# A change to a kernel

A Trainium2 kernel in raw Bass. Each change is traced through the code before it is run; then its result is given, and at the end why.

## The inputs

From the reference program:

~~~python
kernel_name = 'mk_gnn_preln_d2_gnn_r8_34df1c'
~~~

The reference program's inputs, by name, type and shape:

~~~text
x: float32 [12500, 128]
src: int32 [200000]
dst: int32 [200000]
edge_attr_128: float32 [200000, 128]
edge_weight1: float32 [200000, 1]
L0_gnn_eps: float32 [1]
L0_gnn_W1: float32 [128, 128]
L0_gnn_b1: float32 [128]
L0_gnn_W2: float32 [128, 128]
L0_gnn_b2: float32 [128]
L1_gnn_gamma: float32 [128]
L1_gnn_beta: float32 [128]
L1_gnn_Wt: float32 [256, 128]
L1_gnn_bt: float32 [128]
L1_gnn_Wq: float32 [128, 128]
L1_gnn_bq: float32 [128]
L1_gnn_Wk: float32 [128, 128]
L1_gnn_bk: float32 [128]
L1_gnn_Wv: float32 [128, 128]
L1_gnn_bv: float32 [128]
~~~

## The kernel

This version passes the check below. Parts that the changes do not touch are left out, as marked.

~~~python
from contextlib import ExitStack
import numpy as np
import concourse.bass as bass
from concourse import mybir
from concourse.alu_op_type import AluOpType as ALU
F32 = mybir.dt.float32
I32 = mybir.dt.int32
BF16 = mybir.dt.bfloat16
ACT = mybir.ActivationFunctionType
AX = mybir.AxisListType
P = 128
D = 128
N = 12500
# ... lines 14 to 20 left out
NCH = -(-E // CHUNK)
# ... lines 22 to 29 left out
TILES = -(-(N + WIN) // P)
NP = TILES * P
PARTS = 4
WIDE = 96
QSPAN = SPAN - WIN + WIDE
NW = -(-(N + QSPAN) // P) * P
# ... lines 36 to 48 left out
MT = 2
MW = MT * P
STEPS = 7
assert (NCH - MID_PEEL) % 4 == 2 and 2 ** STEPS >= NCH and NCH * P == NP and NP >= MW
assert TILES % (2 * GT) == 0 and NBLK % PB == 0 and NCH % 4 == 2 and HALF <= 512
def wait(eng, sem, value):
    if isinstance(value, int) and value <= 0:
        return
    eng.wait_ge(sem, value)
def wait_alone(eng, ready, sem, value):
    if isinstance(value, int):
        wait(eng, sem, value)
# ... lines 61 to 63 left out
    eng.wait_ge(sem, value)
def engine_loop(eng, start, end):
    return eng.bass.Fori(start, end, engines=[eng.engine], hint_back_edge=True, head_slot={eng.engine: 0})
class Chunk:
    def __init__(self, base, n):
# ... lines 69 to 72 left out
        self.last = base is None and n == NCH - 1
        self.at = n if base is None else None
# ... lines 75 to 98 left out
def build_gnn(nc, a):
    with ExitStack() as ctx:
        def sb(name, shape, dt=F32):
            return ctx.enter_context(nc.sbuf_tensor(name, shape, dt))
        h0 = nc.dram_tensor("h0_rows", [NP, D], F32, kind="Internal").ap()
        res = nc.dram_tensor("residual_rows", [NP, D], F32, kind="Internal").ap()
        arow = nc.dram_tensor("source_rows", [NP, D], F32, kind="Internal").ap()
        qk = nc.dram_tensor("qk_cols", [D, NW], F32, kind="Internal").ap()
        ck = nc.dram_tensor("qk_bias_cols", [1, NW], F32, kind="Internal").ap()
        fades = nc.dram_tensor("fades", [2, SPAN], F32, kind="Internal").ap()
        first = nc.dram_tensor("first_starts", [1, NBLK + NCH], F32, kind="Internal").ap()
        g = {
            "acc": sb("acc", [P, NW]),
            "ident": sb("ident", [P, P]),
            "ones": sb("ones", [P, P]),
            "iota": sb("iota", [P, WIN]),
            "dst": sb("dst", [P, NBLK, SUB]),
            "rel": sb("rel", [P, NBLK, SUB]),
            "start": sb("start", [1, NBLK + NCH]),
            "span": sb("span", [1, 1], I32),
            "spots": [sb("spots_first", [1, NCH]), sb("spots_later", [1, NCH])],
            "spot": sb("spot", [1, NCH]),
            "pos": sb("pos", [1, NCH], I32),
            "idx0": sb("idx0", [P, COLS], I32),
            "rows_init": sb("rows_init", [33, 1]),
            "ln_eps": sb("ln_eps", [P, 1]),
            "eps1": sb("eps1", [P, 1]),
            "spare": sb("spare", [1, 1]),
# ... lines 127 to 133 stand in the diff
            g["rows"] = rows
            attention_sweeps(nc, a, g, arow, qk, ck, fades, first, res, span)
class Stage:
    def __init__(self, nc, ctx, name):
        self.nc, self.ctx, self.name, self.sems = nc, ctx, name, []
    def sb(self, name, shape, dt=F32):
        return self.ctx.enter_context(self.nc.sbuf_tensor(f"{self.name}_{name}", shape, dt))
    def two(self, name, shape, dt=F32):
        return [self.sb(f"{name}{j}", shape, dt) for j in range(2)]
    def ps(self, name, shape=(P, 512)):
        return self.ctx.enter_context(self.nc.psum_tensor(f"{self.name}_{name}", list(shape), F32))
    def sem(self, name):
        s = self.ctx.enter_context(self.nc.semaphore(f"{self.name}_{name}"))
        self.sems.append(s)
        return s
    def sem2(self, name):
        return [self.sem(f"{name}_{j}") for j in range(2)]
    def renew(self):
        self.nc.gpsimd.dma_reset()
        self.done()
    def done(self):
        numbers = sorted(s.num for s in self.sems)
        at = 0
        while at < len(numbers):
            end = at
            while end + 1 < len(numbers) and numbers[end + 1] == numbers[end] + 1:
                end += 1
            self.nc.sync.sem_clear(range(numbers[at], numbers[end] + 1))
            at = end + 1
        self.nc.all_engine_barrier()
def head(nc, a, g, first, qk, ck, raw0, raw1, idx, weights):
    with ExitStack() as ctx:
        st = Stage(nc, ctx, "head")
# ... lines 167 to 173 stand in the diff
        by_block = st.sb("by_block", [PB, KB, BLOCK], I32)
        by_edge = st.sb("by_edge", [P, NBLK, SUB], I32)
        low, high = st.sb("low_p", [PB, KB]), st.sb("high_p", [PB, KB])
        low_row, high_row, wide = (st.sb(x, [1, NBLK]) for x in ("low_row", "high_row", "wide"))
        chunk_low, latest = st.sb("chunk_low", [1, NCH]), st.sb("latest", [1, NCH])
        steps_i, steps = st.sb("steps_i", [1, NCH], I32), st.sb("steps", [1, NCH])
        ahead, falls = st.sb("ahead", [1, NCH]), st.sb("falls", [1, NCH])
        lag = [st.sb(f"lag{k}", [1, 2 ** STEPS + NCH]) for k in range(2)]
        three, reach, again = st.sb("three", [1, 3]), st.sb("reach", [1, 1]), st.sb("again", [1, 1])
        widest = st.sb("widest", [1, 1])
        steps_ready, lagged, judged = st.sem("steps_ready"), st.sem("lagged"), st.sem("judged")
        start = g["start"]
        low_ps, high_ps = st.ps("low_ps", (P, 1024)), st.ps("high_ps", (P, 1024))
        dst_in, blocks_in = st.sem("dst_in"), st.sem("blocks_in")
        low_ready, high_ready, low_turned = st.sem("low_ready"), st.sem("high_ready"), st.sem("low_turned")
        high_turned, copied, chunks_ready = st.sem("high_turned"), st.sem("copied"), st.sem("chunks_ready")
        latest_ready, start_ready, tables_ready = st.sem("latest_ready"), st.sem("start_ready"), st.sem("tables_ready")
        by_chunk = lambda x: x.rearrange("p (c b) -> p c b", b=BPC)
        ctx.callback(st.done)
        block = ctx.enter_context(nc.Block())
        @block.sync
        def _(sp):
            sp.dma_start(g["idx0"][:, :], a["src_chunks"][0:1].rearrange("a p k -> p (a k)")).then_inc(idx_in, 16)
            sp.dma_start(by_block[:, :, :], a["dst_blocks"].rearrange("(k p) e -> p k e", p=PB)).then_inc(blocks_in, 16)
            sp.dma_start(idx[1][:, :], a["src_chunks"][1]).then_inc(idx1_in, 16)
            sp.dma_start(by_edge[:, :, :], a["dst_cols"].rearrange("p (b s) -> p b s", s=SUB)).then_inc(dst_in, 16)
            sp.dma_start(g["eps1"][:, :], a["eps"].to_broadcast([P, 1])).then_inc(eps_in, 16)
            for tile, rows in weights:
                sp.dma_start(tile[:, :], rows).then_inc(g["weights_in"], 16)
# ... lines 203 to 213 stand in the diff
            gp.memset(g["ident"][:, :], 0.0).then_inc(zeroed, 1)
            gp.iota(iota_i[:, :], pattern=[[1, WIN]], base=0, channel_multiplier=0).then_inc(iota_ready, 1)
            gp.iota(tiles_i[:, :], pattern=[[P, NCH]], base=0, channel_multiplier=0).then_inc(iota_ready, 1)
            gp.iota(steps_i[:, :], pattern=[[MW, NCH]], base=0, channel_multiplier=0).then_inc(steps_ready, 1)
            gp.wait_ge(zeroed, 1)
            gp.affine_select(out=g["ident"][:, :], in_=g["ident"][:, :], compare_op=ALU.not_equal, fill=1.0,
                             base=0, pattern=[[-1, P]], channel_multiplier=1).then_inc(identity_ready, 1)
            gp.wait_ge(identity_ready, 1)
            gp.wait_ge(idx_in, 16)
            gather_chunk(gp, g["idx0"], a["x"], raw0, g["raw0_in"])
            gp.wait_ge(idx1_in, 16)
            gather_chunk(gp, idx[1], a["x"], raw1, g["raw1_in"], cols=range(AHEAD))
        @block.scalar
        def _(act):
            act.wait_ge(ones_ready, 1)
            act.activation(g["acc"][:, :], g["ones"][:, 0:1].to_broadcast([P, NW]), ACT.Copy, scale=0.0).then_inc(acc_ready, 1)
            act.wait_ge(acc_ready, 1)
        @block.vector
        def _(v):
            v.memset(zero[:, :], 0.0).then_inc(zero_ready, 1)
            v.memset(g["ones"][:, :], 1.0).then_inc(ones_ready, 1)
            v.memset(g["ln_eps"][:, :], LN_EPS).then_inc(init_ready, 1)
            v.memset(g["rows_init"][:, :], 0.0).then_inc(init_ready, 1)
            v.wait_ge(init_ready, 2)
            v.memset(g["rows_init"][0:1, :], -BIG).then_inc(init_ready, 1)
            v.wait_ge(iota_ready, 2)
            v.tensor_copy(g["iota"][:, :], iota_i[:, :]).then_inc(float_ready, 1)
            v.tensor_scalar(g["spots"][1][:, :], tiles_i[:, :], float(NP - MW), None, ALU.min).then_inc(float_ready, 1)
# ... lines 242 to 267 left out
            v.tensor_scalar(ahead[0:1, 0:NCH - 1], lows[0:1, 1:NCH], float(-MW), 0.0, ALU.add, ALU.max).then_inc(judged, 1)
            v.memset(ahead[0:1, NCH - 1:NCH], float(NP - MW)).then_inc(judged, 1)
# ... lines 270 to 288 left out
            v.tensor_scalar(three[0:1, 2:3], g["spots"][0][0:1, NCH - 1:NCH], -1.0, float(NP - MW),
# ... lines 290 to 299 left out
            v.wait_ge(init_ready, 3)
        @block.tensor
        def _(pe):
            pe.wait_ge(identity_ready, 1)
            def turn(column, out, ready, turned):
                pe.wait_ge(ready, 1)
                for k in range(KB):
                    at = 512 * (k // 4) + PB * (k % 4)
                    mm = pe.matmul(out[0:1, at:at + PB], column[:, k:k + 1], g["ident"][0:PB, 0:PB], start=True, stop=True)
                mm.then_inc(turned, 1)
            turn(low, low_ps, low_ready, low_turned)
            turn(high, high_ps, high_ready, high_turned)
# ... lines 312 to 336 left out
def spot(eng, reg, g, c):
    eng.load([reg], g["pos"][0:1, bass.ds(c, 1)])
    return eng.snap(reg, min_val=0, max_val=NP - MW)
def onehot_op(v, g, out, c, op=ALU.is_equal):
    rel = g["rel"][:, bass.ds(c * BPC, BPC), :].rearrange("p b s -> p (b s)")
    return v.tensor_tensor(out[:, :, :], g["iota"][:, :].unsqueeze(1).to_broadcast([P, COLS, WIN]),
                           rel.unsqueeze(2).to_broadcast([P, COLS, WIN]), op)
def load_bases(eng, regs, g, c):
    eng.load(regs, g["base"][0:1, bass.ds(c * BPC, BPC)])
def load_span(eng, reg, g, c):
    eng.load([reg], g["base"][0:1, bass.ds(NBLK + c, 1)])
def load_offsets(eng, regs, g, c):
    eng.load(regs, g["offset"][0:1, bass.ds(c * BPC, BPC)])
# ... lines 350 to 353 left out
def moment_buffers(st, g, name, tiles=MT):
    return {"stats": st.sb(name + "_stats", [P, tiles, 6]), "mv": st.sb(name + "_mv", [P, tiles, 2]),
            **{k: st.sb(f"{name}_{k}", [P, tiles]) for k in ("std", "rstd", "shift")}}
def moment_sems(st, name):
    return {k: st.sem(f"{name}_{k}") for k in ("stats", "means", "std", "rstd", "shift")}
# ... lines 359 to 378 left out
def gather_chunk(gp, idx, rows, out, done, op=ALU.bypass, cols=range(COLS)):
    for k in cols:
        gp.indirect_dma_start(out=out[:, k, :], out_offset=None, in_=rows[:, :], compute_op=op,
                              in_offset=bass.IndirectOffsetOnAxis(ap=idx[:, k:k + 1], axis=0)).then_inc(done, 16)
def gin_sweeps(nc, a, g, h0, first, res, arow, qk, ck):
    with ExitStack() as ctx:
        st = Stage(nc, ctx, "gin")
# ... lines 386 to 393 left out
        head(nc, a, g, first, qk, ck, raw0, raw1, idx, weights)
# ... lines 395 to 397 left out
        h0n, zT = st.sb("n_h0", [P, MT, D]), st.sb("n_zT", [P, MW])
# ... lines 399 to 401 left out
        x, r, A = st.two("x", [P, MT, D]), st.two("r", [P, MT, D]), st.two("A", [P, MT, D])
        u, hT, q = st.sb("n_u", [P, MW]), st.sb("n_hT", [P, MW]), st.sb("n_q", [P, MW])
        y, x1, h2, hn = (st.sb("n_" + k, [P, MT, D]) for k in ("y", "x1", "h2", "hn"))
        kq, cq = st.two("kq", [P, MW]), st.two("cq", [1, MW])
        m1, m2 = moment_buffers(st, g, "m1"), moment_buffers(st, g, "m2")
        zeros = st.sb("zeros", [1, SPAN], BF16)
        sums = [st.ps(f"sums{j}") for j in range(2)]
        uy_bank, ta_bank, qk_bank, c_bank = (st.ps(k) for k in ("uy_bank", "ta_bank", "qk_bank", "c_bank"))
        u_ps, y_ps = uy_bank[:, 0:MW], uy_bank[:, MW:2 * MW]
        t_ps, a_ps = ta_bank[:, 0:MW], ta_bank[:, MW:2 * MW]
        q_ps, k_ps, c_ps = qk_bank[:, 0:MW], qk_bank[:, MW:2 * MW], c_bank[0:1, 0:MW]
        z_ps = c_bank[:, MW:2 * MW]
        bank = [qk_bank, c_bank]
        capped = hs[3][0:1, :, :].rearrange("p k d -> p (k d)")[:, 0:NBLK + NCH]
        w = {"capped": st.sem("w_capped"), "tables": st.sem("w_tables"), "spread": st.sem("w_spread")}
        held, lists_again = st.sem("held"), st.sem("lists_again")
        idx_in, gathered = ([st.sem(f"{k}_{n}") for n in range(4)] for k in ("idx_in", "gathered"))
        x_in, r_out, a_out, q_out = st.sem2("x_in"), st.sem2("r_out"), st.sem2("a_out"), st.sem2("q_out")
        hot_ready, sums_ready, added = st.sem("hot_ready"), st.sem("sums_ready"), st.sem("added")
        s1, s2 = moment_sems(st, "s1"), moment_sems(st, "s2")
        xg_in, h_out = ([st.sem(f"{x}_{u}") for u in range(4)] for x in ("xg_in", "h_out"))
        sg, sr, s0 = moment_sems(st, "sg"), moment_sems(st, "sr"), moment_sems(st, "s0")
        hg_ready, rows_normed = st.sem("hg_ready"), st.sem("rows_normed")
        names = ("h0n", "z_ps", "zT", "u_ps", "u_sb", "y_ps", "y_sb", "x1", "h2", "r", "hn", "t_ps", "hT", "a_ps", "a_sb",
# ... lines 426 to 432 stand in the diff
        u_reg = nc.tensor.alloc_register("gin_u_spot")
        nc.vector.tensor_copy(g["spot"][:, :], g["spots"][0][:, :]).then_inc(spot_ready, 1)
        nc.vector.wait_ge(spot_ready, 1)
        nc.vector.wait_ge(g["start_out"], 16)
        nc.vector.wait_ge(g["raw0_in"], 16 * COLS)
        nc.vector.wait_ge(g["raw1_in"], 16 * AHEAD)
        for eng in (nc.tensor, nc.scalar, nc.vector):
            eng.wait_ge(weights_in, 16 * len(weights))
        x_groups = a["x"].rearrange("(g t p) d -> g p t d", t=GT, p=P)
        h_groups = h0.rearrange("(g t p) d -> g p t d", t=GT, p=P)
        one = lambda rows, G: rows[G:G + 1].rearrange("a p t d -> p (a t) d")
        groups = [range(sum(NODE_PARTS[:n]), sum(NODE_PARTS[:n + 1])) for n in range(len(NODE_PARTS))]
        assert sum(NODE_PARTS) == GROUPS
        landed = lambda m: 16 * (COLS * (m.g + (1 if m.k else 0)) - (AHEAD if m.k == 1 else 0))
        tail = [st.sem(f"tail{q}") for q in range(QUADS - 1)]
        listed = lambda m: 16 * (m.g - (0 if m.k else 1))
        raw_row = lambda n, k: raw0[:, k, :] if n == 0 else raw1[:, k, :] if n == 1 and k < AHEAD else hs[n % 4][:, k, :]
        rows_at = lambda rows, at: rows[bass.ds(at, MW), :].rearrange("(t p) d -> p t d", p=P)
        nc.vector.memset(zeros[:, :], 0.0).then_inc(spot_ready, 1)
        nc.vector.wait_ge(spot_ready, 2)
        with nc.Fori(0, span + 1, WIN):
# ... lines 454 to 459 stand in the diff
                    def list_of(m):
                        wait(sp, gathered[m.k], landed(Chunk(m.base, m.n - 4)))
                        sp.dma_start(idx[m.k][:, :], src[bass.ds(m.c, 1)].rearrange("a p k -> p (a k)")).then_inc(idx_in[m.k], 16)
                    def first_lists():
                        for m in range(NCH - 4, NCH - 1):
                            sp.wait_ge(gathered[m % 4], landed(Chunk(None, m)))
                        for q in range(QUADS - 1):
                            sp.wait_ge(tail[q], 64)
                        for n in range(1, 5):
                            sp.dma_start(idx[n % 4][:, :], src[n]).then_inc(lists_again, 16)
                    def step(a2, a1, f, p0, p1, p2, r4, a5):
                        if a2 and a2.at is not None and 3 < a2.at < 7:
                            list_of(Chunk(None, a2.at + 1))
                        if a2 and (a2.at is None or a2.at > 7):
                            list_of(a2)
                        if p0:
                            m = p0
                            if m.at == 0:
                                sp.wait_ge(w["tables"], 7)
                            at = spot(sp, x_reg, g, m.c)
                            wait(sp, s["x1"], m.c - 1)
                            sp.dma_start(x[m.j][:, :, :], rows_at(a["x"], at)).then_inc(x_in[m.j], 16)
                        if f and f.at is not None and f.at < len(groups):
                            for G in groups[f.at]:
                                node_rows(G)
                        if a5:
                            m = a5
                            at = spot(sp, a_reg, g, m.c)
                            wait_alone(sp, w["tables"], a_out[1 - m.j], 16 * (m.h + m.j))
                            wait(sp, s["a_sb"], m.c + 1)
# ... lines 490 to 498 stand in the diff
                            wait_alone(sp, w["tables"], r_out[1 - m.j], 16 * (m.h + m.j))
                            wait(sp, s["r"], m.c + 1)
                            sp.dma_start(rows_at(res, at), r[m.j][:, :, :]).then_inc(r_out[m.j], 16)
                        if p2 and p2.at == NCH - 1:
                            first_lists()
                    over_stages(sp, step, 6, MID_PEEL, 2)
                    sp.wait_ge(lists_again, 64)
# ... lines 506 to 512 stand in the diff
                        if f and f.at != 0:
                            if f.at == 3:
                                gp.wait_ge(w["tables"], 7)
                            if f.at == RAW:
                                for u in range(4):
                                    gp.wait_ge(h_out[u], 16 * len(range(u, GROUPS, 4)))
                            wait(gp, idx_in[f.k], listed(f))
                            wait(gp, sums_ready, f.c - 3)
                            hold(gp, g, held, f.c - 1)
                            if f.last:
                                for q in range(QUADS - 1):
                                    gather_chunk(gp, idx[f.k], h0, hs[f.k], tail[q], cols=range(4 * q, 4 * q + 4))
                            else:
                                gather_chunk(gp, idx[f.k], a["x"] if f.at is not None and f.at < RAW else h0, hs[f.k], gathered[f.k],
                                             cols=range(AHEAD if f.at == 1 else 0, COLS))
                    over_stages(gp, step, 6, MID_PEEL)
                @block.tensor
                def _(pe):
                    spread_starts(pe, g, w, capped, bank)
                    pe.wait_ge(w["tables"], 7)
                    def add_rows(bk):
                        c, j = bk.c, bk.j
                        if not bk.last:
                            wait(pe, gathered[bk.k], landed(bk))
                        if bk.at is not None and bk.at < RAW:
                            pe.wait_ge(rows_normed, COLS * (bk.at + 1))
                        wait(pe, hot_ready, c + 1)
                        wait(pe, added, c - 1)
                        load_offsets(pe, pe_regs, g, c)
                        pe.matmul(sums[j][:, 0:SPAN], zeros[0:1, 0:P], zeros[:, :], start=True, stop=True, skip_group_check=True)
                        for b in range(BPC):
                            off = inside(pe, pe_regs[b])
                            if bk.last and b % 2 == 0 and b // 2 < QUADS - 1:
                                pe.wait_ge(tail[b // 2], 64)
                            for k in range(b * SUB, (b + 1) * SUB):
                                mm = pe.matmul(sums[j][:, bass.ds(off, WIN)], hs[bk.k][:, k, :], hot[j][:, k, :],
                                               start=False, stop=True, skip_group_check=True)
                        mm.then_inc(sums_ready, 1)
                    def first_product(m):
                        at = spot(pe, u_reg, g, m.c)
                        wait(pe, added, m.c + 1)
                        wait(pe, s["u_sb"], m.c)
                        pe.matmul(u_ps, W["W1"][:, :], g["acc"][:, bass.ds(at, MW)], start=True, stop=False)
                        wait(pe, s["zT"], m.c + 1)
                        pe.matmul(u_ps, W["W1"][:, :], zT[:, :], start=False, stop=True).then_inc(s["u_ps"], 1)
                    def turn_own(m):
                        wait(pe, s["h0n"], (m.c + 1) * MT)
                        wait(pe, s["zT"], m.c)
                        for t in range(MT):
                            mm = pe.transpose(z_ps[:, t * P:(t + 1) * P], h0n[:, t, :], g["ident"][:, :])
                        mm.then_inc(s["z_ps"], 1)
                    def second_product(m):
                        wait(pe, s["u_sb"], m.c + 1)
                        wait(pe, s["y_sb"], m.c)
                        for t in range(MT):
                            mm = pe.matmul(y_ps[:, t * P:(t + 1) * P], u[:, t * P:(t + 1) * P], W["W2"][:, :],
                                           start=True, stop=True)
                        mm.then_inc(s["y_ps"], 1)
                    def turn(m):
                        wait(pe, s["hn"], (m.c + 1) * MT)
                        wait(pe, s["hT"], m.c)
                        for t in range(MT):
                            mm = pe.transpose(t_ps[:, t * P:(t + 1) * P], hn[:, t, :], g["ident"][:, :])
                        mm.then_inc(s["t_ps"], 1)
                    def by_source(m):
                        wait(pe, s["hT"], m.c + 1)
                        wait(pe, s["a_sb"], m.c)
                        for t in range(MT):
                            mm = pe.matmul(a_ps[:, t * P:(t + 1) * P], hT[:, t * P:(t + 1) * P], W["Wt"][:, :],
                                           start=True, stop=True)
                        mm.then_inc(s["a_ps"], 1)
                        wait(pe, s["q_sb"], m.c)
                        pe.matmul(q_ps, W["Wq"][:, :], hT[:, :], start=True, stop=True).then_inc(s["q_ps"], 1)
                    def by_target(m):
                        wait(pe, s["q_sb"], m.c + 1)
                        wait(pe, s["c_sb"], m.c)
                        pe.matmul(k_ps, W["WkT"][:, :], q[:, :], start=True, stop=True)
                        pe.matmul(c_ps, col["bk"][:, 0:1], q[:, :], start=True, stop=True).then_inc(s["kc_ps"], 1)
                    def step(f, bk, p1, p2, r4, a5):
# ... lines 592 to 602 stand in the diff
                            by_target(p2)
                        if bk and not raw:
                            add_rows(bk)
                    over_stages(pe, step, 6, MID_PEEL)
                @block.scalar
                def _(act):
                    def node_root(G):
                        m = mg[G % 2]
                        act.wait_ge(sg["means"], (G + 1) * GT)
                        wait(act, sg["rstd"], G - 1)
                        act.activation(m["std"][:, :], m["mv"][:, :, 1], ACT.Sqrt, bias=g["ln_eps"][:, 0:1]).then_inc(sg["std"], 1)
                    def node_rows(G):
                        m, u = mg[G % 2], G % 4
                        act.wait_ge(sg["shift"], G + 1)
                        wait(act, h_out[u], 16 * (G // 4))
                        for t in range(GT):
                            act.activation(hg[u][:, t, :], xg[u][:, t, :], ACT.Relu, bias=m["shift"][:, t:t + 1],
                                           scale=m["rstd"][:, t:t + 1]).then_inc(hg_ready, 1)
                        act.wait_ge(hg_ready, (G + 1) * GT)
                        act.dma_start(one(h_groups, G), hg[u][:, :, :]).then_inc(h_out[u], 16)
                    def edge_rows(n):
                        deviation(act, mr, sr, n, g, COLS)
                        act.wait_ge(sr["shift"], n + 1)
                        for k in range(COLS):
                            act.activation(hs[n % 4][:, k, :], raw_row(n, k), ACT.Relu, bias=mr["shift"][:, k:k + 1],
# ... lines 628 to 651 left out
                    def key(m):
                        wait(act, s["kc_ps"], m.c + 1)
                        wait(act, q_out[m.j], 32 * m.h)
                        act.activation(kq[m.j][:, :], k_ps, ACT.Copy, scale=float(D) ** -0.5).then_inc(s["k_sb"], 1)
                        act.activation(cq[m.j][:, :], c_ps, ACT.Copy, scale=float(D) ** -0.5).then_inc(s["c_sb"], 1)
# ... lines 657 to 668 left out
                    def step(f, bk, p1, p2, r4, a5):
# ... lines 670 to 678 left out
                        if p1:
                            take_own(p1)
                            relu(p1)
                        if p2:
                            affine(p2)
                        if p1:
                            deviation(act, m1, s1, p1.c, g)
                        if p2:
                            query(p2)
                        if bk:
                            deviation(act, m0, s0, bk.c, g)
                        if p1:
                            norm1(p1)
                        if bk:
                            norm0(bk)
                        if p2:
                            key(p2)
                        if p1:
                            deviation(act, m2, s2, p1.c, g)
                            norm2(p1)
                    over_stages(act, step, 6, MID_PEEL)
                @block.vector
                def _(v):
# ... lines 702 to 737 left out
                    def add_sums(bk):
                        load_span(v, sum_reg, g, bk.c)
                        nodes = g["acc"][:, bass.ds(window(v, sum_reg), SPAN)]
                        wait(v, sums_ready, bk.c + 1)
                        wait(v, s["u_ps"], bk.c - 1)
                        wait(v, added, bk.c)
                        v.tensor_tensor(nodes, nodes, sums[bk.j][:, 0:SPAN], ALU.add).then_inc(added, 1)
                    def step(f, bk, p1, p2, r4, a5):
                        if f:
                            wait(v, sums_ready, f.c - 1)
                            onehot_op(v, g, hot[f.j], f.c).then_inc(hot_ready, 1)
                        if bk and bk.at is not None and bk.at < RAW:
                            edge_rows(bk.at)
                        if f and f.at is not None and f.at < len(groups):
                            for G in groups[f.at]:
                                node_moments(G)
                                if G > 0:
                                    node_scales(G - 1)
                            if G == GROUPS - 1:
                                node_scales(G)
                        if p1:
                            residual(p1)
                        if p2:
                            sources(p2)
                        if p1:
                            wait(v, s["h2"], p1.c * MT)
                            scales(v, m1, s1, p1.c)
                        if bk:
                            own(bk)
                        if p1:
                            renorm(p1)
# ... lines 769 to 778 stand in the diff
            st.renew()
        return span
def attention_sweeps(nc, a, g, arow, qk, ck, fades, first, res, span):
    with ExitStack() as ctx:
        st = Stage(nc, ctx, "attention")
        acc, rows = g["acc"], g["rows"]
        wgt = st.two("wgt", [P, COLS])
        idx = st.two("idx", [P, COLS], I32)
        t = [st.sb(f"t{k}", [P, COLS, D]) for k in range(4)]
        evT = [st.sb(f"evT{half}", [P, CHUNK // 2]) for half in range(2)]
        w_edge, wv, bv = st.sb("w_edge", [P, D]), st.sb("wv", [P, D + 1]), st.sb("bv", [33, D + 1])
        rr, den, rden = st.two("rr", [P, MT, D]), st.sb("den", [P, MT]), st.sb("rden", [P, MT])
        pairs = st.sb("pairs", [P, BPC, WIN])
        tc, lines = st.sb("tc", [P, MW]), st.sb("lines", [65, SPAN])
        mnew, own_total, fade_row = lines[0:1, :], lines[32:33, 0:MW], lines[64:65, :]
        tT = st.two("tT", [P, 512])
        qw, cw = st.two("qw", [P, QSPAN]), st.two("cw", [P, SPAN])
        zeros = st.sb("zeros", [1, QSPAN], BF16)
        miss, attn = st.sb("miss", [P, COLS, WIN]), st.sb("attn", [P, COLS])
        biased = st.sb("biased", [P, COLS, WIN])
        masked = st.two("masked", [P, COLS, WIN])
        xm = st.sb("xm", [P, CW])
        bm = st.sb("bm", [2 * WIN, BPC // 2])
        mdiff, fade = st.sb("mdiff", [1, SPAN]), st.two("fade", [P, SPAN])
        e_hot = st.two("e_hot", [P, COLS, WIDE])
# ... lines 804 to 807 left out
        bank = [xm_bank, row_bank]
        end_ps = xm_bank[:, 0:MT * (D + 1)].rearrange("p (t n) -> p t n", t=MT)
        w = {"capped": st.sem("w_capped"), "tables": st.sem("w_tables"), "spread": st.sem("w_spread")}
        held = st.sem("held")
        rr_in, o_out = st.sem2("rr_in"), st.sem2("o_out")
        idx_in, qw_in, fade_in, fade_out = (st.sem2(x) for x in ("idx_in", "qw_in", "fade_in", "fade_out"))
        gathered = [[st.sem(f"gathered_{k}_{q}") for q in range(QUADS)] for k in range(4)]
        ev_in, edge_in = st.sem2("ev_in"), g["edge_in"]
# ... lines 816 to 820 left out
        s = {k: st.sem("a_" + k) for k in names}
# ... lines 822 to 829 left out
        rows_at = lambda rows, at: rows[bass.ds(at, MW), :].rearrange("(t p) d -> p t d", p=P)
        start_in, cleared, rows_ready = g["start_in"], g["cleared"], g["rows_ready"]
# ... lines 832 to 834 left out
        nc.scalar.activation(rows[:, :], g["ones"][0:33, 0:1].to_broadcast([33, NW]), ACT.Copy,
                             scale=g["rows_init"][:, 0:1]).then_inc(rows_ready, 1)
        nc.sync.dma_start(w_edge[:, :], a["Wt"][D:2 * D, :]).then_inc(edge_in, 16)
        nc.sync.dma_start(wv[:, 0:D], a["Wv"]).then_inc(edge_in, 16)
        nc.sync.dma_start(bv[32:33, 0:D], a["bv"].rearrange("(a d) -> a d", a=1)).then_inc(edge_in, 16)
        nc.tensor.wait_ge(edge_in, 48)
        split = NW // 2
        nc.scalar.activation(acc[:, split:], g["ones"][:, 0:1].to_broadcast([P, NW - split]), ACT.Copy,
                             scale=0.0).then_inc(rows_ready, 1)
        nc.vector.memset(acc[:, 0:split], 0.0).then_inc(cleared, 1)
        nc.vector.memset(zeros[:, :], 0.0).then_inc(cleared, 1)
        for j in range(2):
            nc.vector.memset(e_hot[j][:, :, WIN:], 0.0).then_inc(cleared, 1)
        nc.vector.memset(wv[:, D:D + 1], 0.0).then_inc(cleared, 1)
        nc.vector.memset(bv[32:33, D:D + 1], 1.0).then_inc(cleared, 1)
        nc.vector.tensor_copy(g["spot"][:, :], g["spots"][0][:, :]).then_inc(cleared, 1)
        nc.vector.wait_ge(cleared, 7)
        nc.vector.wait_ge(start_in, 16)
        with nc.Fori(0, span + 1, WIN):
            with nc.Block() as block:
                @block.sync
                def _(sp):
                    def loads(f):
                        c, h, j = f.c, f.h, f.j
                        k, uses = f.two_before
                        if f.at == 0:
                            for n in (1, 2):
                                sp.dma_start(idx[n % 2][:, :], src[n]).then_inc(idx_in[n % 2], 16)
                        else:
                            load_span(sp, sp_reg, g, c)
                        if f.at is None or f.at > 2:
                            wait(sp, gathered[k][QUADS - 1], 64 * uses)
                            sp.dma_start(idx[j][:, :], src[bass.ds(c, 1)].rearrange("a p k -> p (a k)")).then_inc(idx_in[j], 16)
                        for half in range(2):
                            wait(sp, s["pre_ps"], QUADS * (c - 1) + 2 * half + 2)
                            sp.dma_start(evT[half][:, :],
                                         a["edge_attr_cols"][bass.ds(c, 1), :, half * CHUNK // 2:(half + 1) * CHUNK // 2].rearrange(
                                             "a d e -> d (a e)")).then_inc(ev_in[half], 16)
                        wait(sp, s["attn"], c - 1)
                        sp.dma_start(wgt[j][:, :], a["wgt_cols"][:, bass.ds(c * COLS, COLS)]).then_inc(wgt_in[j], 16)
# ... lines 875 to 880 stand in the diff
                    def spread_fade(bk):
                        c, h, j = bk.c, bk.h, bk.j
                        wait(sp, fade_out[j], 16 * (h + 1))
                        sp.dma_start(fade[j][:, :], fades[j:j + 1, :].to_broadcast([P, SPAN])).then_inc(fade_in[j], 16)
                    def own_rows(e):
                        at = spot(sp, rr_reg, g, e.c)
                        wait_alone(sp, w["tables"], o_out[e.j], 16 * e.h)
                        sp.dma_start(rr[e.j][:, :, :], rows_at(res, at)).then_inc(rr_in[e.j], 16)
                    def store(e):
                        at = spot(sp, o_reg, g, e.c)
                        wait_alone(sp, w["tables"], o_out[1 - e.j], 16 * (e.h + e.j))
                        wait(sp, s["end_sum"], e.c + 1)
                        sp.dma_start(rows_at(a["out"], at), rr[e.j][:, :, :]).then_inc(o_out[e.j], 16)
                    def step(f, mid, late, last, c4, c5, c6):
                        if c6:
                            store(c6)
                        if f:
                            loads(f)
                        if last:
                            spread_fade(last)
                        if c4:
                            own_rows(c4)
                    over_stages(sp, step, 7, 2 * PEEL)
                    for j in range(2):
                        sp.wait_ge(o_out[j], 16 * (NCH // 2))
                @block.gpsimd
                def _(gp):
                    def step(f, bk):
                        if f:
# ... lines 910 to 914 left out
                            for q in range(QUADS - 1 if f.last else QUADS):
# ... lines 916 to 919 left out
                def _(pe):
                    spread_starts(pe, g, w, capped, bank)
                    def turn_rows(f, q):
                        c, h, j = f.c, f.h, f.j
                        if not f.last or q < QUADS - 1:
# ... lines 925 to 942 left out
                    def scores(f, q):
# ... lines 944 to 947 left out
                        for n in range(4 * q, 4 * q + 4):
# ... lines 949 to 951 left out
                            mm = pe.matmul(sc_ps[:, o:o + WIDE], tT[q % 2][:, (n % 4) * P:(n % 4 + 1) * P],
                                           qw[j][:, bass.ds(off, WIDE)], start=True, stop=True)
# ... lines 954 to 971 left out
                    def sums(bk):
# ... lines 973 to 978 left out
                        for b, off in enumerate(offs):
                            for k in range(b * SUB, (b + 1) * SUB):
                                mm = pe.matmul(sum_ps[:, bass.ds(off, WIDE)], t[bk.k][:, k, :], e_hot[j][:, k, :],
# ... lines 982 to 985 left out
                        for b, off in enumerate(offs):
                            mm = pe.matmul(tot_ps[0:33, bass.ds(off, WIN)], g["ones"][:, 0:33], pairs[:, b, :],
# ... lines 988 to 998 left out
                    def step(f, mid, late, last, e):
# ... lines 1000 to 1031 left out
                def _(act):
# ... lines 1033 to 1051 left out
                    def take(e):
# ... lines 1053 to 1055 left out
                        act.activation(tc[:, :], acc[:, bass.ds(at, MW)], ACT.Copy).then_inc(s["took"], 1)
                        act.activation(own_total[:, :], rows[32:33, bass.ds(at, MW)], ACT.Copy).then_inc(s["took"], 1)
# ... lines 1058 to 1062 left out
                    def step(f, mid, late, last, e):
# ... lines 1064 to 1077 left out
                        if last:
                            take(last)
                    over_stages(act, step, 5, 2 * PEEL)
                @block.vector
                def _(v):
# ... lines 1083 to 1088 left out
                    def score(f):
                        c, h, j = f.c, f.h, f.j
                        load_offsets(v, block_regs, g, c)
                        for b in range(BPC):
# ... lines 1093 to 1099 left out
                            v.tensor_tensor(biased[:, cols, :], sc_ps[:, o:o + SUB * WIN].rearrange("p (s n) -> p s n", s=SUB),
                                            cw[j][:, bass.ds(off, WIN)].unsqueeze(1).to_broadcast([P, SUB, WIN]),
# ... lines 1102 to 1120 left out
                    def add_sums(last):
                        c, h, j = last.c, last.h, last.j
                        load_span(v, last_reg, g, c)
                        at = window(v, last_reg)
                        nodes, total = acc[:, bass.ds(at, SPAN)], rows[32:33, bass.ds(at, SPAN)]
                        wait(v, fade_in[j], 16 * (h + 1))
                        wait(v, s["took"], 2 * c)
                        v.tensor_tensor(nodes, nodes, fade[j][:, :], ALU.mult).then_inc(s["faded"], 1)
                        v.tensor_tensor(total, total, fade[j][32:33, :], ALU.mult).then_inc(s["sfaded"], 1)
                        wait(v, s["sums_ps"], c + 1)
                        wait(v, s["faded"], c + 1)
                        v.tensor_tensor(nodes, nodes, sum_ps[:, 0:SPAN], ALU.add).then_inc(s["added"], 1)
                        wait(v, s["sfaded"], c + 1)
                        v.tensor_tensor(total, total, tot_ps[32:33, 0:SPAN], ALU.add).then_inc(s["sadded"], 1)
# ... lines 1135 to 1139 left out
                    def raise_maxima(bk):
                        c = bk.c
                        load_span(v, mid_reg, g, c)
                        top = rows[0:1, bass.ds(window(v, mid_reg), SPAN)]
                        load_offsets(v, block_regs, g, c)
                        if bk.at == 0:
                            v.wait_ge(rows_ready, 2)
# ... lines 1147 to 1149 left out
                        for b, off in enumerate(offs):
                            some = mnew[0:1, bass.ds(off, WIN)]
# ... lines 1152 to 1162 left out
                    def below_maxima(bk, offs):
                        c, h, j = bk.c, bk.h, bk.j
                        for b, off in enumerate(offs):
# ... lines 1166 to 1168 left out
                            v.tensor_tensor(masked[j][:, cols, :], masked[j][:, cols, :],
                                            row_bank[:, bass.ds(off, WIN)].unsqueeze(1).to_broadcast([P, SUB, WIN]),
# ... lines 1171 to 1187 left out
                    def step(f, mid, late, last, e):
                        if last:
                            add_sums(last)
# ... lines 1191 to 1210 left out
def kernel(x, src, dst, edge_attr_128, edge_weight1, L0_gnn_eps, L0_gnn_W1, L0_gnn_b1, L0_gnn_W2, L0_gnn_b2,
# ... lines 1212 to 1222 left out
    arrays = {
        "x": np.pad(np.asarray(x), ((0, NP - N), (0, 0))),
# ... lines 1225 to 1239 left out
    a["out"] = nc.dram_tensor("out_rows", [NP, D], F32, kind="ExternalOutput").ap()
# ... lines 1241 to 1243 left out
~~~

## The check

Each version is built for the chip and then run in the instruction-level simulator with its race detector on. The run must end, and the outputs must be finite and agree with the reference within bounds. A version can fail by a data race, a semaphore race, a deadlock, NaN or inf, wrong values, a read of memory that it has not written, or a refusal by the build. The simulator fills memory that was never written with NaN and refuses most reads of bytes that still belong to an earlier tile. The race detector takes semaphore waits and drains, with what follows from them, as order. Queue order serves between TensorE's matmuls and transposes, except in the row-tile case below; on another engine it does not order a compute instruction's write after an earlier compute instruction's read, whatever the distance. It also counts as data races, when nothing orders them, two engines on one PSUM bank and 32-partition quadrant, reads included; two matmuls from different row tiles of one tiling mode into one bank and quadrant; and two Pool instructions in which different Q7 cores both read or both write the same 16 partitions, the cores being counted from each operand's start partition. A wait on an engine's compute instruction covers its earlier compute instructions. Most reads of SBUF or PSUM bytes last written under another tensor's name are refused, padding included.

## Change 1, to the kernel above

~~~diff
--- before.py
+++ after.py
@@ -127,7 +127,7 @@
         }
         places = sb("places", [33, NBLK + NCH], I32)
         g["base"], g["offset"] = places[0:1, :], places[32:33, 0:NBLK]
-        for k in ("weights_in", "spot_ready", "raw0_in", "raw1_in", "start_out", "start_in", "cleared", "rows_ready", "edge_in"):
+        for k in ("weights_in", "spot_ready", "raw0_in", "raw1_in", "start_out", "start_in", "cleared", "rows_ready", "edge_in", "keys_out"):
             g[k] = ctx.enter_context(nc.semaphore(k))
         span = gin_sweeps(nc, a, g, h0, first, res, arow, qk, ck)
         with nc.sbuf_tensor("rows", [33, NW], F32) as rows:
@@ -167,7 +167,7 @@
         iota_i = st.sb("iota_i", [P, WIN], I32)
         tiles_i = st.sb("tiles_i", [1, NCH], I32)
         zero = st.sb("zero", [P, NW - NP])
-        zero_ready, pads_out, init_ready = st.sem("zero_ready"), st.sem("pads_out"), st.sem("init_ready")
+        zero_ready, init_ready = st.sem("zero_ready"), st.sem("init_ready")
         zeroed, identity_ready, iota_ready = st.sem("zeroed"), st.sem("identity_ready"), st.sem("iota_ready")
         eps_in, ones_ready, float_ready = st.sem("eps_in"), st.sem("ones_ready"), st.sem("float_ready")
         idx_in, idx1_in, lists_in, acc_ready = (st.sem(x) for x in ("idx_in", "idx1_in", "lists_in", "acc_ready"))
@@ -203,11 +203,11 @@
             for n in range(2, 5):
                 sp.dma_start(idx[n % 4][:, :], a["src_chunks"][n]).then_inc(lists_in, 16)
             sp.wait_ge(zero_ready, 1)
-            sp.dma_start(qk[:, NP:NW], zero[:, :]).then_inc(pads_out, 16)
-            sp.dma_start(ck[:, NP:NW], zero[0:1, :]).then_inc(pads_out, 16)
+            sp.dma_start(qk[:, NP:NW], zero[:, :]).then_inc(g["keys_out"], 16)
+            sp.dma_start(ck[:, NP:NW], zero[0:1, :]).then_inc(g["keys_out"], 16)
             sp.wait_ge(start_ready, 2)
             sp.dma_start(first, start[:, :]).then_inc(g["start_out"], 16)
-            sp.wait_ge(pads_out, 32)
+            sp.wait_ge(g["keys_out"], 32)
             sp.wait_ge(lists_in, 48)
         @block.gpsimd
         def _(gp):
@@ -426,7 +426,7 @@
                  "q_ps", "q_sb", "kc_ps", "k_sb", "c_sb")
         s = {k: st.sem("m_" + k) for k in names}
         src = a["src_chunks"]
-        weights_in, spot_ready = g["weights_in"], g["spot_ready"]
+        weights_in, spot_ready, keys_out = g["weights_in"], g["spot_ready"], g["keys_out"]
         sum_reg = nc.vector.alloc_register("gin_span")
         pe_regs = [nc.tensor.alloc_register(f"gin_win{b}") for b in range(BPC)]
         x_reg, r_reg, a_reg = (nc.sync.alloc_register(f"gin_{k}") for k in ("x_spot", "r_spot", "a_spot"))
@@ -454,6 +454,8 @@
             with nc.Block() as block:
                 @block.sync
                 def _(sp):
+                    sp.wait_ge(keys_out, 32)
+                    sp.sem_clear(range(keys_out.num, keys_out.num + 1))
                     def node_rows(G):
                         wait(sp, hg_ready, (G - 3) * GT)
                         sp.dma_start(xg[G % 4][:, :, :], one(x_groups, G)).then_inc(xg_in[G % 4], 16)
@@ -490,9 +492,9 @@
                             sp.dma_start(rows_at(arow, at), A[m.j][:, :, :]).then_inc(a_out[m.j], 16)
                             wait_alone(sp, w["tables"], q_out[1 - m.j], 32 * (m.h + m.j))
                             wait(sp, s["k_sb"], m.c + 1)
-                            sp.dma_start(qk[:, bass.ds(at, MW)], kq[m.j][:, :]).then_inc(q_out[m.j], 16)
+                            sp.dma_start(qk[:, bass.ds(at, MW)], kq[m.j][:, :]).then_inc(keys_out if m.last else q_out[m.j], 16)
                             wait(sp, s["c_sb"], m.c + 1)
-                            sp.dma_start(ck[:, bass.ds(at, MW)], cq[m.j][:, :]).then_inc(q_out[m.j], 16)
+                            sp.dma_start(ck[:, bass.ds(at, MW)], cq[m.j][:, :]).then_inc(keys_out if m.last else q_out[m.j], 16)
                         if r4:
                             m = r4
                             at = spot(sp, r_reg, g, m.c)
@@ -506,7 +508,7 @@
                     for j in range(2):
                         sp.wait_ge(r_out[j], 16 * (NCH // 2))
                         sp.wait_ge(a_out[j], 16 * (NCH // 2))
-                        sp.wait_ge(q_out[j], 32 * (NCH // 2))
+                        sp.wait_ge(q_out[j], 32 * (NCH // 2 - j))
                 @block.gpsimd
                 def _(gp):
                     def step(f, bk, p1, p2, r4, a5):
@@ -592,11 +594,13 @@
                         raw = bk and bk.at is not None and bk.at < RAW
                         if raw:
                             add_rows(bk)
-                        if p2:
+                        if p2 and not (p1 and p1.last):
                             turn(p2)
                         if p1:
                             turn_own(p1)
                             first_product(p1)
+                            if p2 and p1.last:
+                                turn(p2)
                             second_product(p1)
                         if p2:
                             by_source(p2)
@@ -769,10 +773,12 @@
                         if bk:
                             wait(v, s["h0n"], bk.c * MT)
                             scales(v, m0, s0, bk.c)
+                        if bk and bk.last:
+                            add_sums(bk)
                         if p1:
                             wait(v, s["hn"], p1.c * MT)
                             scales(v, m2, s2, p1.c)
-                        if bk:
+                        if bk and not bk.last:
                             add_sums(bk)
                     over_stages(v, step, 6, MID_PEEL)
                     v.wait_ge(added, NCH)
@@ -875,6 +881,7 @@
                         if f.at == 0:
                             sp.wait_ge(w["tables"], 7)
                             load_span(sp, sp_reg, g, c)
+                            sp.wait_ge(g["keys_out"], 32)
                         at = window(sp, sp_reg)
                         sp.dma_start(qw[j][:, :], qk[:, bass.ds(at, QSPAN)]).then_inc(qw_in[j], 16)
                         sp.dma_start(cw[j][:, :], ck[:, bass.ds(at, SPAN)].to_broadcast([P, SPAN])).then_inc(qw_in[j], 16)
~~~

### Trace

1. The diff in order.
 - `g` gains the semaphore `keys_out`, outside every `Stage`.
 - `head` drops `pads_out`; the two pad stores to `qk` and `ck` count on `keys_out`, and the sync queue waits for 32.
 - The gin sync block opens with `wait_ge(keys_out, 32)` and a `sem_clear` of it.
 - The last chunk's `qk` and `ck` stores count on `keys_out`, not `q_out[1]`; the closing `q_out` wait becomes `32 * (NCH // 2 - j)`.
 - TensorE: when `p1.last`, `turn(p2)` moves from before `turn_own(p1)` to after `first_product(p1)`. Banks: `ta_bank`, `c_bank`, `uy_bank`.
 - VectorE: when `bk.last`, `add_sums(bk)` moves ahead of the `m2` scales.
 - Attention sync: chunk 0 waits for `keys_out` at 32 before the first `qw`/`cw` loads.

2. Sizes. N = 12500 and P = 128 give 98 tiles if WIN is at most 44. The asserts ask `NCH * P == NP` and `NCH % 4 == 2`; 98 fits both. The last chunk is then 97, with j = 1 and h = 48. The argument below needs only that it is the last one.

3. Can `keys_out` be met by the wrong increments? Head adds 16 + 16 and waits for 32. `Stage.done` clears only `self.sems`, so 32 survives. In the first sweep sync waits for 32 and clears to 0. The last chunk's two stores, issued later by the same sequencer, bring it back to 32. The next sweep waits for that 32 and clears again. Attention waits for 32 without a clear, which also holds on its later sweeps. The Trainium skill's DMA page says only the full count means all data landed; two DMAs with 32 awaited is the full count. No ambiguity here.

4. Does the `q_out` arithmetic agree? For j = 0 there are 49 chunks, giving 32 * 49. For j = 1 there are 48 after chunk 97 leaves, giving 32 * (49 - 1). Chunk 97's `wait_alone` asks `q_out[0]` for 32 * (48 + 1), which is reached. `key(97)` asks `q_out[1]` for 32 * 48, also reached.

5. Is `kq[1]` safe while its last store may be in flight into the next sweep? `key(1)` there follows from `x_in`, whose DMA sync issues after the `keys_out` wait, through `x1`, `hn`, `hT`, `q` and `kc_ps`. That orders it. At the change to attention the gin tiles are released while the store may still read `kq[1]` and `cq[1]`. Attention's early writes (memsets of `zeros` and `e_hot`, DMAs into `wv`, `evT`, `idx`) precede its `keys_out` wait. Whether one shares the bytes depends on addresses formed with left-out allocations, so this stays open as a possible race.

6. VectorE reorder in the step with bk = 97, p1 = 96, p2 = 95. `add_sums(97)` waits for `sums_ready` at 98, from `add_rows(97)`. TensorE issues that at the end of the same step, after `by_target(95)`. The latter needs `q_sb` from ACT's `query(95)`, which comes before ACT needs the `m2` scales. So `add_sums(97)` can finish before `scales(m2, 96)`, and no cycle appears in the printed orders.

7. TensorE reorder in the step with p1 = 97, p2 = 96. Old order: `turn(96)`, `turn_own(97)`, `first_product(97)`. New order: `turn_own(97)`, `first_product(97)`, `turn(96)`. Can `first_product(97)` hang? It needs `added` at 98, which VectorE supplies in the earlier step; `zT` at 98, from ACT's `take_own(97)`, the first `p1` call in its step; and `u_sb` at 97, from the step before. None needs `turn(96)` first. No hang follows.

8. Which waits went with the moved `turn`? It opens with `wait(pe, s["hn"], (m.c + 1) * MT)`. For m = 96 that is 194, so it used to hold TensorE until ACT's `norm2(96)`. ACT's earlier step ran, in order, `norm1(96)`, `norm0(97)`, `key(95)`, `deviation(m2)`, `norm2(96)`. Waiting for `norm2(96)` therefore also covered `key(95)`. Now `turn_own(97)` goes first, with only `h0n` at 98 * 2 = 196 and `zT` at 97.

9. `uy_bank`: could `u_ps` of 97 meet a read of `y_ps` of 96? `norm1(96)` depends on the moments of `x1` and precedes `norm0(97)` on ACT; `residual(96)` precedes `add_sums(97)` on VectorE. The waits for `h0n` and `added` cover both, so this bank closes as far as the printed order shows.

10. `c_bank`: `c_ps = c_bank[0:1, 0:MW]` and `z_ps = c_bank[:, MW:2 * MW]` share one bank and, on partitions 0 to 31, one quadrant. `turn_own(97)` writes `z_ps` on all partitions. `key(95)` reads `c_ps` by `act.activation(cq[m.j][:, :], c_ps, ...)`. What keeps them apart?
 - `h0n` at 196 comes from `norm0(97)`, printed on ACT before `key(95)`; it says nothing of `key(95)`.
 - `zT` at 97 comes from `take_own(96)`, at the start of that ACT step, earlier still.
 - The preceding TensorE work is `by_target(95)`, which waits for `c_sb` at 95, meaning `key(94)`; then `add_rows(97)`, which waits for `tail`, `hot_ready` 98, `added` 96 and the register loads. None comes from `key(95)`.
 - The TensorE step is fully printed, with no other wait between `add_rows(97)` and `turn_own(97)`.

 So nothing orders the transposes into `z_ps` after ACT's read of `c_ps` of chunk 95. The Trainium skill's PSUM page says a TensorE write and a ScalarE read in one bank and quadrant collide even at disjoint columns.

11. Is the middle trip safe, to confirm the mechanism? With p1 = 50, `turn(49)` first waits for `hn` 100, from `norm2(49)`, which follows `key(48)` on ACT; then `turn_own(50)` writes the bank. The protection is absent only at `p1.last`, exactly the new branch.

12. Weighing: the unordered pair of step 10 is present on every schedule, in the first gin sweep, ahead of attention. The overlay of step 5 is only possible and comes later. The counts of `keys_out` and `q_out` hold. The forecast is a data race reported as a PSUM bank conflict on `c_bank`, between TensorE's transpose for the last chunk and ACT's read of `c_ps` two chunks back.

Verdict before the run: it fails with a data race (chance of passing: 6 in 100).

### Result

The version failed with a data race.

~~~text
PsumBankConflict: PSUM bank conflict (core 0): PE WRITE(gin_c_bank) and the earlier Activation READ(gin_c_bank) both use PSUM bank 5, partitions 0-31, and nothing orders them: the earlier instruction is Activation instruction #1646 and engine PE is only synchronized with Activation instructions through #1644.
Prior Instruction I-4014 : ACT Activation out=[dt.float32@gin_cq1_set:[[256, 1], [1, 256]]] in=[dt.float32@gin_c_bank_set:[[512, 1], [1, 256]], 0, 0.08838834764831845, 0] func=ActivationFunctionType.Copy  update:S[gin_m_c_sb]++1
Current Instruction I-3190 :  PE Matmult wait:S[gin_m_zT]>=97 out=[dt.float32@gin_c_bank_set+256:[[512, 128], [1, 128]]] in=[dt.float32@ident_set:[[128, 128], [1, 128]], dt.float32@gin_n_h0_set:[[256, 128], [1, 128]]] start_tensor_calc=True stop_tensor_calc=True is_transpose=True tile_size=(128, 128) tile_position=(0, 0) 
~~~

## Trying a fix

Step 10 found this. Activation #1646, update `gin_m_c_sb`, writes `cq1` from `c_bank`: `key(95)`. PE's transpose, waiting `gin_m_zT` >= 97, is `turn_own(97)`, ordered only through #1644. The last trip needs `c_sb` at 96 before `turn_own`; `turn` may stay moved.

~~~diff
--- before.py
+++ after.py
@@ -598,4 +598,6 @@
                             turn(p2)
                         if p1:
+                            if p1.last:
+                                wait(pe, s["c_sb"], p1.c - 1)
                             turn_own(p1)
                             first_product(p1)
~~~

`c_sb` reaches 96 when `key(95)` finishes reading `c_bank`, so both transposes of chunk 97 follow that read. `key(95)` needs `by_target(95)`, already issued, and nothing from the waiting trip, so no cycle is seen. The moved `turn(96)` keeps its `hn` wait. What remains is step 5: attention may write bytes of `kq[1]` or `cq[1]` while their stores read them. The unprinted allocations decide that, so the chance is moderate. Chance of passing: 71 in 100.

The patched version passed the check.

The run confirms that the wait for `c_sb` at 96 removes the conflict and adds no deadlock; the patched version was not run on a chip. It cures the fault: the awaited increment is the one that ends `key(95)`'s read. It gives up the start of `turn_own(97)` ahead of that read; the moved `turn(96)`, `add_sums(97)` and `keys_out` stay. That nothing ahead of `key(95)` on ACT needs the waiting trip rests partly on left-out bodies and on `over_stages`; the run ended without a deadlock.

## Why change 1 failed

The check's bank rule decides: two engines on one PSUM bank and 32-partition quadrant need an order, even at disjoint columns. The Trainium skill's PSUM page gives the same rule for the hardware. Before the change, `turn(96)` and its `hn` wait stood ahead of `turn_own(97)` and covered `key(95)`. On a chip, harm comes if the two overlap in time: `PSUM_COLLISION` and wrong data read.

The trace in hindsight. The forecast was right. Step 10 decided it, with step 8 naming the lost wait.

Steps 6 to 11 rest partly on left-out lines: the bodies of `take_own`, `query`, `norm0` and `norm2`, the readers of `y_ps` and the order in `over_stages`.

Step 5's doubt, `kq[1]` and `cq[1]` still being stored when attention begins, concerns lines that the patched version keeps. That version passed, so the checker found no such race in its run.

To carry over. When a call is moved later on an engine, list what its opening wait covered for the calls that now run before it. In PSUM, check every pair of accesses by two engines to one bank and quadrant, disjoint columns included.
